# Start-up rework: first W1 chunk folded with the unnormalised rotation matrix, block 0 of x split by token halves, and load, fold and split order rearranged across the engines

A Trainium2 kernel in raw Bass, reviewed for correctness before it was run.

## The reference

~~~python
import numpy as np
import jax
import jax.numpy as jnp
def _softmax(x, axis=-1):
    return jax.nn.softmax(x, axis=axis)
def _gelu(x):
    return jax.nn.gelu(x, approximate=True)
def _silu(x):
    return jax.nn.silu(x)
def _sigmoid(x):
    return jax.nn.sigmoid(x)
def _layernorm(x, axis=-1, eps=1e-05):
    m = jnp.mean(x, axis=axis, keepdims=True)
    v = jnp.var(x, axis=axis, keepdims=True)
    return (x - m) / jnp.sqrt(v + eps)
def _scatter_add(tgt, idx, src, axis=0):
    return tgt.at[idx].add(src)
def _segment_sum(src, seg, n):
    return jax.ops.segment_sum(src, seg, n)
kernel_name = 'mk_adaln_ffn_d1_seqx_r4_23ee62'
def setup_inputs(seed: int=0):
    np.random.seed(seed)
    _w = jnp.asarray
    def _rec_inputs():
        import jax
        import jax.numpy as jnp
        _rk = jax.random.key(seed)
        x = -0.0003929 + 0.9999 * jax.random.normal(jax.random.fold_in(_rk, 1), (2, 1024, 256), jnp.float32)
        _lenS = 1024 - jax.random.randint(jax.random.fold_in(_rk, 7), (2,), 0, max(1, 1024 // 4) + 1, jnp.int32)
        _lenS2 = 1024 - jax.random.randint(jax.random.fold_in(_rk, 8), (2,), 0, max(1, 1024 // 4) + 1, jnp.int32)
        cond_256 = -0.0209273 + 1.04763 * jax.random.normal(jax.random.fold_in(_rk, 11), (2, 64), jnp.float32)
        return (x, cond_256)
    x, cond_256 = _rec_inputs()
    def _L0_cond_setup():
        import jax, jax.numpy as jnp
        import numpy as np
        EPS = 1e-08
        def hamilton(q1, q2):
            w1, x1, y1, z1 = (q1[..., i, :] for i in range(4))
            w2, x2, y2, z2 = (q2[..., i, :] for i in range(4))
            w = w1 * w2 - x1 * x2 - y1 * y2 - z1 * z2
            x = w1 * x2 + x1 * w2 + y1 * z2 - z1 * y2
            y = w1 * y2 - x1 * z2 + y1 * w2 + z1 * x2
            z = w1 * z2 + x1 * y2 - y1 * x2 + z1 * w2
            return jnp.stack([w, x, y, z], axis=-2)
        def _normalize(q):
            return q / jnp.sqrt(jnp.sum(q * q, axis=0, keepdims=True) + EPS)
        key = jax.random.key(seed)
        k1, k2, k3, k4 = jax.random.split(key, 4)
        B, T, d_model = (4, 1024, 256)
        quat_dim = d_model // 4
        x = jax.random.normal(k1, (B, T, d_model), dtype=jnp.float32)
        q_left = jax.random.normal(k2, (4, quat_dim), dtype=jnp.float32)
        q_right = jax.random.normal(k3, (4, quat_dim), dtype=jnp.float32)
        spectral_gate = jax.random.uniform(k4, (1, 1, 1, quat_dim), dtype=jnp.float32)
        return {'x': x, 'q_left': q_left, 'q_right': q_right, 'spectral_gate': spectral_gate}
    _L0_cond_all = _L0_cond_setup()
    _L0_cond_in = {k: v for k, v in _L0_cond_all.items() if k in ('q_right', 'spectral_gate')}
    del _L0_cond_all
    def _L0_ffn_setup():
        import jax, jax.numpy as jnp
        import numpy as np
        E = 8
        key = jax.random.key(seed)
        k0, k1, k2, k3 = jax.random.split(key, 4)
        B, S, H, F = (4, 1024, 256, 1024)
        x = jax.random.normal(k0, (B, S, H), jnp.float32)
        Wr = jax.random.normal(k1, (E, H), jnp.float32) * 0.02
        W1 = jax.random.normal(k2, (E, H, F), jnp.float32) * 0.02
        b1 = jnp.zeros((E, F), jnp.float32)
        W2 = jax.random.normal(k3, (E, F, H), jnp.float32) * 0.02
        b2 = jnp.zeros((E, H), jnp.float32)
        return {'x': x, 'Wr': Wr, 'W1': W1, 'b1': b1, 'W2': W2, 'b2': b2}
    _L0_ffn_all = _L0_ffn_setup()
    _L0_ffn_in = {k: v for k, v in _L0_ffn_all.items() if k in ('Wr', 'W1', 'b1', 'W2', 'b2')}
    del _L0_ffn_all
    return {'x': x, 'cond_256': cond_256, 'L0_cond_q_right': _L0_cond_in['q_right'], 'L0_cond_spectral_gate': _L0_cond_in['spectral_gate'], 'L0_ffn_Wr': _L0_ffn_in['Wr'], 'L0_ffn_W1': _L0_ffn_in['W1'], 'L0_ffn_b1': _L0_ffn_in['b1'], 'L0_ffn_W2': _L0_ffn_in['W2'], 'L0_ffn_b2': _L0_ffn_in['b2']}
def reference(x, cond_256, L0_cond_q_right, L0_cond_spectral_gate, L0_ffn_Wr, L0_ffn_W1, L0_ffn_b1, L0_ffn_W2, L0_ffn_b2):
    import jax
    import jax.numpy as jnp
    def _L0_cond_ref(x, q_left, q_right, spectral_gate):
        import jax, jax.numpy as jnp
        import numpy as np
        EPS = 1e-08
        def hamilton(q1, q2):
            w1, x1, y1, z1 = (q1[..., i, :] for i in range(4))
            w2, x2, y2, z2 = (q2[..., i, :] for i in range(4))
            w = w1 * w2 - x1 * x2 - y1 * y2 - z1 * z2
            x = w1 * x2 + x1 * w2 + y1 * z2 - z1 * y2
            y = w1 * y2 - x1 * z2 + y1 * w2 + z1 * x2
            z = w1 * z2 + x1 * y2 - y1 * x2 + z1 * w2
            return jnp.stack([w, x, y, z], axis=-2)
        def _normalize(q):
            return q / jnp.sqrt(jnp.sum(q * q, axis=0, keepdims=True) + EPS)
        B, T, d_model = x.shape
        quat_dim = d_model // 4
        x_quat = x.reshape(B, T, 4, quat_dim)
        x_spectral = jnp.fft.fft(x_quat, axis=1)
        x_filtered = jnp.fft.ifft(x_spectral * spectral_gate, axis=1).real.astype(x.dtype)
        q_left_n = _normalize(q_left)
        q_right_n = _normalize(q_right)
        conj_sign = jnp.array([1.0, -1.0, -1.0, -1.0], dtype=x.dtype)[:, None]
        q_right_conj = q_right_n * conj_sign
        x_right = hamilton(x_filtered, q_right_conj)
        x_rotated = hamilton(q_left_n, x_right)
        return x_rotated.reshape(B, T, d_model)
    def _L0_ffn_ref(x, Wr, W1, b1, W2, b2):
        import jax, jax.numpy as jnp
        import numpy as np
        E = 8
        B, S, H = x.shape
        xf = x.reshape(-1, H)
        probs = jax.nn.softmax(xf @ Wr.T, axis=-1)
        eid = E - 1
        h = jax.nn.gelu(xf @ W1[eid] + b1[eid], approximate=False)
        y = (h @ W2[eid] + b2[eid]) * probs[:, eid:eid + 1]
        return y.reshape(B, S, H)
    x = x + _L0_ffn_ref(_L0_cond_ref(x, cond_256, L0_cond_q_right, L0_cond_spectral_gate), L0_ffn_Wr, L0_ffn_W1, L0_ffn_b1, L0_ffn_W2, L0_ffn_b2)
    return x
_drawn_inputs = setup_inputs
def setup_inputs(seed=0):
    import zlib
    import numpy as np
    out = dict(_drawn_inputs(seed))
    spreads = {'L0_ffn_b1': (0.0, 0.8), 'L0_ffn_b2': (0.0, 0.613)}
    factors = {'cond_256': 4.916,
     'L0_cond_q_right': 4.464,
     'L0_cond_spectral_gate': 7.619,
     'L0_ffn_Wr': 8.0,
     'L0_ffn_W1': 4.579,
     'L0_ffn_W2': 4.243}
    for name, (base, spread) in spreads.items():
        noise = np.random.default_rng([zlib.crc32(name.encode()), seed]).standard_normal(out[name].shape)
        drawn = base * np.exp(spread * noise) if base else spread * noise
        out[name] = jnp.asarray(drawn.astype(out[name].dtype))
    for name, factor in factors.items():
        out[name] = (out[name] * factor).astype(out[name].dtype)
    return out
~~~

## The kernel before

This version passed the check below.

~~~python
from contextlib import ExitStack
import numpy as np
import concourse.bass as bass
from concourse import mybir
F32 = mybir.dt.float32
F32R = mybir.dt.float32r
ALU = mybir.AluOpType
ACT = mybir.ActivationFunctionType
AX = mybir.AxisListType
P = 128
EPS = 1e-8
def rotation_terms():
    w, x, y, z = range(4)
    B = [[(w, 1), (x, 1), (y, 1), (z, 1)],
         [(x, -1), (w, 1), (z, -1), (y, 1)],
         [(y, -1), (z, 1), (w, 1), (x, -1)],
         [(z, -1), (y, -1), (x, 1), (w, 1)]]
    J = [[0, -1, -1, -1], [1, 0, -1, 1], [1, 1, 0, -1], [1, -1, 1, 0]]
    component = np.zeros((4, 4, 4), int)
    sign = np.zeros((4, 4, 4), np.float32)
    for o in range(4):
        for c in range(4):
            terms = [B[o][c]] + [(B[k][c][0], J[o][k] * B[k][c][1]) for k in range(4) if k != o]
            for t, (q, s) in enumerate(terms):
                component[o, c, t], sign[o, c, t] = q, s
    return component, sign
def adaln_ffn(nc, x, quat_rows, router_rows, W1, W2, b2, out):
    n_batch, n_seq, C = x.shape
    n_experts, _, F = W1.shape
    E7 = n_experts - 1
    LANES = C // 4
    BLOCK = 512
    N_BLOCKS = n_batch * n_seq // BLOCK
    LAST = N_BLOCKS - 1
    TT = BLOCK // P
    SQ = 32
    QUADS = P // SQ
    KC = C // P
    FT = F // P
    SLOTS = 4
    LAG = 2
    NE = n_experts
    N_QUAT = 4 + 16 + 1
    WARM_UP = 6
    CHUNK = 2 * P
    N_CHUNKS = F // CHUNK
    W2_TILES = 2
    assert C == KC * P == CHUNK and KC == 2 and FT == 2 * N_CHUNKS and N_CHUNKS == 4
    x_blocks = x.rearrange("a (b p j) c -> (a b) p j c", p=P, j=TT)
    x_squares = x.rearrange("a (b t n) (q c) -> (a b) q t n c", t=SQ, n=QUADS * TT, q=QUADS)
    out_blocks = out.rearrange("a (b p j) c -> (a b) p j c", p=P, j=TT)
    with ExitStack() as ctx:
        def sb(name, shape, dt=F32):
            return ctx.enter_context(nc.sbuf_tensor(name, shape, dt))
        def sem(name):
            return ctx.enter_context(nc.semaphore(name))
        ident = sb("ident", [P, P])
        lane_eye = sb("lane_eye", [P, SQ])
        quats = sb("quats", [P, KC * N_QUAT + 16])
        lane_quats = quats[:, 0:KC * N_QUAT].rearrange("p (k n) -> p k n", k=KC)
        left_terms = lane_quats[:, :, 0:4]
        right_terms = lane_quats[:, :, 4:20]
        gate = lane_quats[:, :, 20:21]
        signs = quats[:, KC * N_QUAT:]
        squares = sb("squares", [P, KC, 2 + 1 + 4 + 1])
        norms = sb("norms", [P, 2, KC])
        inv_norms = sb("inv_norms", [P, 2, KC])
        minus_half = sb("minus_half", [P, 2, KC])
        signed = sb("signed", [P, KC, 16])
        terms = sb("terms", [P, KC * 4, 4])
        M = sb("M", [P, KC, 4])
        gated = sb("gated", [P, KC, 4])
        R_raw = sb("R_raw", [P, KC * 4, SQ])
        R = sb("R", [P, KC * 4, SQ])
        small_rows = sb("small_rows", [FT, C + P])
        wr_cols = sb("wr_cols", [P, KC, NE])
        b1_cols = sb("b1_cols", [P, FT])
        w1_raw = sb("w1_raw", [P, KC, F])
        b2_all = sb("b2_all", [P, C])
        w2 = sb("w2", [P, FT, C])
        w1_hi = sb("w1_hi", [P, KC, F], F32R)
        w1_lo = sb("w1_lo", [P, KC, F], F32R)
        wr_hi_lo = sb("wr_hi_lo", [P, KC, QUADS, SQ], F32R)
        w2_parts = sb("w2_parts", [P, FT, 2, C], F32R)
        x_in = sb("x_in", [P, TT, C])
        x_sq = sb("x_sq", [P, QUADS * TT, LANES])
        xT = sb("xT", [P, KC, BLOCK])
        xT_hi = [sb(f"xT_hi{i}", [P, KC, BLOCK], F32R) for i in range(2)]
        xT_lo = [sb(f"xT_lo{i}", [P, KC, BLOCK], F32R) for i in range(2)]
        h_all = sb("h_all", [P, SLOTS, BLOCK])
        h_hi = sb("h_hi", [P, SLOTS, BLOCK], F32R)
        h_lo = sb("h_lo", [P, SLOTS, BLOCK], F32R)
        logits_hi_lo = sb("logits_hi_lo", [P, TT, SQ])
        logits = sb("logits", [P, TT, NE])
        logit_max = sb("logit_max", [P, TT])
        shifted = sb("shifted", [P, TT, NE])
        e_const = sb("e_const", [P, 1])
        exps = sb("exps", [P, TT, NE])
        exp_sum = sb("exp_sum", [P, TT])
        inv_sum = sb("inv_sum", [P, TT])
        prob = sb("prob", [P, TT])
        rest = sb("rest", [P, TT, C])
        part = sb("part", [P, TT, C])
        y = sb("y", [P, TT, C])
        warm = sb("warm", [P, P])
        gelu_scratch = sb("gelu_scratch", [P, 1])
        acc = [ctx.enter_context(nc.psum_tensor(f"acc{j}", [P, 512], F32)) for j in range(TT)]
        acc_high = [bank[:, 0:C] for bank in acc]
        acc_low = [bank[:, C:2 * C] for bank in acc]
        pre = [ctx.enter_context(nc.psum_tensor(f"pre{i}", [P, 512], F32)) for i in range(2)]
        lT_bank = ctx.enter_context(nc.psum_tensor("lT_bank", [P, 512], F32))
        extra = ctx.enter_context(nc.psum_tensor("extra", [P, 512], F32))
        logitsT = lT_bank[:, :].rearrange("p (j s t) -> p j s t", j=TT, s=QUADS)
        xT_ps = acc[2:]
        wrT_ps = extra[:, 0:KC * NE].rearrange("p (k e) -> p k e", k=KC)
        b1_ps = extra[:, 32:32 + FT]
        wr_ps = extra[:, 64:64 + KC * NE].rearrange("p (k e) -> p k e", k=KC)
        first_fold_banks = [bank[:, 0:CHUNK] for bank in acc[:KC]]
        fold_banks = [None] + [bank[:, :].rearrange("p (k f) -> p k f", k=KC) for bank in (lT_bank, extra, acc[3])]
        q_loaded = sem("q_loaded")
        small_loaded = sem("small_loaded")
        first_x_loaded = [sem(f"first_x_loaded{i}") for i in range(2)]
        w1_loaded = [sem(f"w1_loaded{i}") for i in range(N_CHUNKS)]
        w2_loaded = [sem(f"w2_loaded{i}") for i in range(FT // W2_TILES)]
        b2_loaded = sem("b2_loaded")
        x_loaded = sem("x_loaded")
        x_sq_loaded = sem("x_sq_loaded")
        stored = sem("stored")
        warm_zeroed = sem("warm_zeroed")
        zeroed = sem("zeroed")
        ident_ready = sem("ident_ready")
        consts_ready = sem("consts_ready")
        wr_padded = sem("wr_padded")
        step = sem("step")
        norms_ready = sem("norms_ready")
        inv_norms_ready = sem("inv_norms_ready")
        R_ready = sem("R_ready")
        small_transposed = sem("small_transposed")
        small_copied = sem("small_copied")
        folded = sem("folded")
        wr_folded = sem("wr_folded")
        wr_hi_ready = sem("wr_hi_ready")
        wr_lo_ready = sem("wr_lo_ready")
        w1_first_hi_ready = sem("w1_first_hi_ready")
        w1_first_lo_ready = sem("w1_first_lo_ready")
        w1_hi_ready = sem("w1_hi_ready")
        w1_lo_ready = sem("w1_lo_ready")
        w2_hi_ready = sem("w2_hi_ready")
        w2_lo_ready = sem("w2_lo_ready")
        first_x_turned = sem("first_x_turned")
        x_turned = sem("x_turned")
        xT_hi_ready = sem("xT_hi_ready")
        xT_lo_ready = sem("xT_lo_ready")
        logitsT_done = sem("logitsT_done")
        logits_turned = sem("logits_turned")
        logits_summed = sem("logits_summed")
        max_ready = sem("max_ready")
        shifted_ready = sem("shifted_ready")
        exps_ready = sem("exps_ready")
        sum_ready = sem("sum_ready")
        inv_sum_ready = sem("inv_sum_ready")
        prob_ready = sem("prob_ready")
        rest_ready = sem("rest_ready")
        pre_done = sem("pre_done")
        h_hi_ready = sem("h_hi_ready")
        h_ready = sem("h_ready")
        h_lo_ready = sem("h_lo_ready")
        acc_done = sem("acc_done")
        tile_done = sem("tile_done")
        part_ready = sem("part_ready")
        y_ready = sem("y_ready")
        block = ctx.enter_context(nc.Block())
        def chunk(i):
            return slice(i * CHUNK, (i + 1) * CHUNK)
        def store(engine, j):
            engine.wait_ge(y_ready, TT * LAST + j + 1)
            engine.dma_start(out_blocks[LAST, :, j, :], y[:, j, :]).then_inc(stored, 16)
        @block.sync
        def _(sp):
            for i in range(2):
                tiles = slice(i * TT // 2, (i + 1) * TT // 2)
                sp.dma_start(x_in[:, tiles, :], x_blocks[0, :, tiles, :]).then_inc(first_x_loaded[i], 16)
            w1_rows = W1[E7].rearrange("(p k) f -> p k f", p=P)
            for i in range(N_CHUNKS):
                sp.dma_start(w1_raw[:, :, chunk(i)], w1_rows[:, :, chunk(i)]).then_inc(w1_loaded[i], 16)
            w2_tiles = W2[E7].rearrange("(t p) c -> p t c", p=P)
            for i in range(FT // W2_TILES):
                tiles = slice(i * W2_TILES, (i + 1) * W2_TILES)
                sp.dma_start(w2[:, tiles, :], w2_tiles[:, tiles, :]).then_inc(w2_loaded[i], 16)
            def load_squares(b):
                for q in range(QUADS):
                    sp.dma_start(x_sq[q * SQ:(q + 1) * SQ, :, :], x_squares[b, q]).then_inc(x_sq_loaded, 16)
            load_squares(1)
            sp.dma_start(b2_all[:, :], b2[E7:E7 + 1, :].to_broadcast([P, C])).then_inc(b2_loaded, 16)
            for b in range(N_BLOCKS):
                if b > 0:
                    sp.wait_ge(y_ready, TT * b)
                    sp.dma_start(out_blocks[b - 1], y[:, :, :]).then_inc(stored, 16)
                if b + 2 < N_BLOCKS:
                    sp.wait_ge(x_turned, KC * (b + 1))
                    load_squares(b + 2)
                if b < LAST:
                    sp.wait_ge(rest_ready, TT * (b + 1))
                    sp.dma_start(x_in[:, :, :], x_blocks[b + 1]).then_inc(x_loaded, 16)
            for j in range(0, TT, 2):
                store(sp, j)
            sp.wait_ge(stored, 16 * (LAST + TT))
        @block.gpsimd
        def _(pool):
            nc.gpsimd.memset(ident[:, :], 0.0).then_inc(zeroed, 1)
            pool.wait_ge(zeroed, 1)
            nc.gpsimd.affine_select(out=ident[:, :], in_=ident[:, :], compare_op=ALU.not_equal, fill=1.0,
                                    base=0, pattern=[[-1, P]], channel_multiplier=1).then_inc(ident_ready, 1)
            nc.gpsimd.memset(minus_half[:, :, :], -0.5).then_inc(consts_ready, 1)
            nc.gpsimd.memset(e_const[:, :], float(np.e)).then_inc(consts_ready, 1)
            nc.gpsimd.memset(wr_hi_lo[:, :, :, :].bitcast(F32), 0.0).then_inc(wr_padded, 1)
            pool.wait_ge(consts_ready, 2)
            pool.wait_ge(norms_ready, 2)
            nc.gpsimd.tensor_tensor(inv_norms[:, :, :], norms[:, :, :], minus_half[:, :, :],
                                    ALU.pow).then_inc(inv_norms_ready, 1)
            for b in range(N_BLOCKS):
                pool.wait_ge(max_ready, b + 1)
                nc.gpsimd.tensor_tensor(shifted[:, :, :], logits[:, :, :],
                                        logit_max[:, :].unsqueeze(2).to_broadcast([P, TT, NE]),
                                        ALU.subtract).then_inc(shifted_ready, 1)
                pool.wait_ge(shifted_ready, b + 1)
                nc.gpsimd.tensor_tensor(exps[:, :, :], e_const[:, :].unsqueeze(2).to_broadcast([P, TT, NE]),
                                        shifted[:, :, :], ALU.pow).then_inc(exps_ready, 1)
        @block.scalar
        def _(act):
            act.dma_start(quats[:, :], quat_rows).then_inc(q_loaded, 16)
            act.dma_start(small_rows[:, :], router_rows).then_inc(small_loaded, 16)
            act.wait_ge(warm_zeroed, 1)
            nc.scalar.activation(gelu_scratch[:, :], warm[:, 0:1], ACT.Gelu)
            def split_x(b, k):
                if b == 0:
                    act.wait_ge(first_x_turned, k + 1)
                else:
                    act.wait_ge(x_turned, KC * (b - 1) + k + 1)
                nc.scalar.activation(xT_hi[b % 2][:, k, :], xT_ps[k][:, :] if b == 0 else xT[:, k, :],
                                     ACT.Copy).then_inc(xT_hi_ready, 1)
            def split_w1(i):
                act.wait_ge(folded, KC * (i + 1))
                nc.scalar.activation(w1_hi[:, :, chunk(i)], fold_banks[i], ACT.Copy).then_inc(w1_hi_ready, 1)
            def split_router():
                act.wait_ge(wr_folded, 1)
                act.wait_ge(wr_padded, 1)
                nc.scalar.activation(wr_hi_lo[:, :, :, 0:NE],
                                     wr_ps.unsqueeze(2).to_broadcast([P, KC, QUADS, NE]),
                                     ACT.Copy).then_inc(wr_hi_ready, 1)
            def gelu(b, f):
                act.wait_ge(pre_done, FT * b + f + 1)
                if f >= SLOTS:
                    act.wait_ge(acc_done, (FT - 1) * b + f + 1 - SLOTS)
                elif b > 0 and f == SLOTS - 1:
                    act.wait_ge(tile_done, TT * b)
                elif b > 0:
                    act.wait_ge(acc_done, (FT - 1) * (b - 1) + FT + f + 1 - SLOTS)
                s = f % SLOTS
                nc.scalar.activation(h_hi[:, s, :], pre[f % 2][:, :], ACT.Gelu,
                                     bias=b1_cols[:, f:f + 1]).then_inc(h_hi_ready, 1)
                nc.scalar.activation(h_all[:, s, :], pre[f % 2][:, :], ACT.Gelu,
                                     bias=b1_cols[:, f:f + 1]).then_inc(h_ready, 1)
            for k in range(KC):
                split_x(0, k)
            split_router()
            split_w1(1)
            act.wait_ge(small_copied, 2)
            for b in range(N_BLOCKS):
                for f in range(FT):
                    gelu(b, f)
                    if b == 0 and f == 0:
                        split_w1(2)
                        split_w1(3)
                    if f == 4 and b < LAST:
                        for k in range(KC):
                            split_x(b + 1, k)
            for j in range(1, TT, 2):
                store(act, j)
        @block.vector
        def _(dve):
            nc.vector.memset(warm[:, :], 0.0).then_inc(warm_zeroed, 1)
            nc.vector.memset(squares[:, :, :], EPS).then_inc(step, 1)
            dve.wait_ge(ident_ready, 1)
            nc.vector.tensor_reduce(lane_eye[:, :], ident[:, :].rearrange("p (o l) -> p l o", l=SQ),
                                    AX.X, ALU.add).then_inc(step, 1)
            dve.wait_ge(q_loaded, 16)
            dve.wait_ge(step, 2)
            nc.vector.tensor_tensor(squares[:, :, 0:2], left_terms[:, :, 0:2], left_terms[:, :, 0:2],
                                    ALU.mult).then_inc(step, 1)
            nc.vector.tensor_tensor(squares[:, :, 3:7], right_terms[:, :, ::4], right_terms[:, :, ::4],
                                    ALU.mult).then_inc(step, 1)
            nc.vector.tensor_tensor(signed[:, :, :], right_terms, signs.unsqueeze(1).to_broadcast([P, KC, 16]),
                                    ALU.mult).then_inc(step, 1)
            dve.wait_ge(step, 4)
            nc.vector.tensor_reduce(norms[:, 0, :], squares[:, :, 0:3], AX.X, ALU.add).then_inc(norms_ready, 1)
            nc.vector.tensor_reduce(norms[:, 1, :], squares[:, :, 3:8], AX.X, ALU.add).then_inc(norms_ready, 1)
            dve.wait_ge(step, 5)
            for k in range(KC):
                nc.vector.tensor_tensor(terms[:, 4 * k:4 * k + 4, :],
                                        signed[:, k, :].rearrange("p (c t) -> p c t", t=4),
                                        left_terms[:, k, :].unsqueeze(1).to_broadcast([P, 4, 4]),
                                        ALU.mult).then_inc(step, 1)
            dve.wait_ge(step, 7)
            nc.vector.tensor_reduce(M[:, :, :].rearrange("p k c -> p (k c)"), terms[:, :, :],
                                    AX.X, ALU.add).then_inc(step, 1)
            dve.wait_ge(step, 8)
            nc.vector.tensor_tensor(gated[:, :, :], M[:, :, :], gate.to_broadcast([P, KC, 4]),
                                    ALU.mult).then_inc(step, 1)
            dve.wait_ge(step, 9)
            nc.vector.tensor_tensor(R_raw[:, :, :], lane_eye[:, :].unsqueeze(1).to_broadcast([P, KC * 4, SQ]),
                                    gated[:, :, :].rearrange("p k c -> p (k c)").unsqueeze(2)
                                    .to_broadcast([P, KC * 4, SQ]), ALU.mult).then_inc(step, 1)
            dve.wait_ge(small_transposed, 1)
            nc.vector.tensor_copy(wr_cols[:, :, :], wrT_ps).then_inc(small_copied, 1)
            nc.vector.tensor_copy(b1_cols[:, :], b1_ps).then_inc(small_copied, 1)
            dve.wait_ge(step, 10)
            dve.wait_ge(inv_norms_ready, 1)
            for k in range(KC):
                mine = slice(4 * k, 4 * k + 4)
                nc.vector.tensor_scalar(R[:, mine, :], R_raw[:, mine, :], inv_norms[:, 0, k:k + 1],
                                        inv_norms[:, 1, k:k + 1], ALU.mult, ALU.mult).then_inc(R_ready, 1)
            def split_x(b, k):
                dve.wait_ge(xT_hi_ready, KC * b + k + 1)
                nc.vector.tensor_tensor(xT_lo[b % 2][:, k, :], xT_ps[k][:, :] if b == 0 else xT[:, k, :],
                                        xT_hi[b % 2][:, k, :].bitcast(F32), ALU.subtract).then_inc(xT_lo_ready, 1)
            def first_w1_high(k):
                dve.wait_ge(folded, k + 1)
                nc.vector.tensor_copy(w1_hi[:, k, chunk(0)], first_fold_banks[k]).then_inc(w1_first_hi_ready, 1)
            def first_w1_low(k):
                dve.wait_ge(w1_first_hi_ready, k + 1)
                nc.vector.tensor_tensor(w1_lo[:, k, chunk(0)], first_fold_banks[k],
                                        w1_hi[:, k, chunk(0)].bitcast(F32),
                                        ALU.subtract).then_inc(w1_first_lo_ready, 1)
            def split_w1(i):
                dve.wait_ge(w1_hi_ready, i)
                nc.vector.tensor_tensor(w1_lo[:, :, chunk(i)], fold_banks[i], w1_hi[:, :, chunk(i)].bitcast(F32),
                                        ALU.subtract).then_inc(w1_lo_ready, 1)
            def split_router():
                dve.wait_ge(wr_hi_ready, 1)
                nc.vector.tensor_tensor(wr_hi_lo[:, :, :, NE:2 * NE],
                                        wr_ps.unsqueeze(2).to_broadcast([P, KC, QUADS, NE]),
                                        wr_hi_lo[:, :, :, 0:NE].bitcast(F32), ALU.subtract).then_inc(wr_lo_ready, 1)
            def split_w2(i):
                tiles = slice(i * W2_TILES, (i + 1) * W2_TILES)
                dve.wait_ge(w2_loaded[i], 16)
                nc.vector.tensor_copy(w2_parts[:, tiles, 0, :], w2[:, tiles, :]).then_inc(w2_hi_ready, 1)
                dve.wait_ge(w2_hi_ready, i + 1)
                nc.vector.tensor_tensor(w2_parts[:, tiles, 1, :], w2[:, tiles, :],
                                        w2_parts[:, tiles, 0, :].bitcast(F32), ALU.subtract).then_inc(w2_lo_ready, 1)
            def turn_x(b):
                dve.wait_ge(x_sq_loaded, 16 * QUADS * b)
                for k in range(KC):
                    nc.vector.transpose(xT[:, k, :].rearrange("p (j t s) -> p j s t", j=TT, s=QUADS),
                                        x_sq[:, :, k::KC].rearrange("p (s j) c -> p j s c", j=TT)
                                        ).then_inc(x_turned, 1)
            def low_hidden(b, f):
                s = f % SLOTS
                dve.wait_ge(h_ready, FT * b + f + 1)
                nc.vector.tensor_tensor(h_lo[:, s, :], h_all[:, s, :], h_hi[:, s, :].bitcast(F32),
                                        ALU.subtract).then_inc(h_lo_ready, 1)
            def logits_of(b):
                dve.wait_ge(logitsT_done, b + 1)
                for s in range(QUADS):
                    rows = slice(s * SQ, (s + 1) * SQ)
                    nc.vector.transpose(logits_hi_lo[rows, :, :], logitsT[rows, :, s, :]).then_inc(logits_turned, 1)
                dve.wait_ge(logits_turned, QUADS * (b + 1))
                nc.vector.tensor_reduce(logits[:, :, :],
                                        logits_hi_lo[:, :, 0:2 * NE].rearrange("p j (h e) -> p j e h", h=2),
                                        AX.X, ALU.add).then_inc(logits_summed, 1)
                dve.wait_ge(logits_summed, b + 1)
                nc.vector.tensor_reduce(logit_max[:, :], logits[:, :, :], AX.X, ALU.max).then_inc(max_ready, 1)
            def probability(b):
                dve.wait_ge(exps_ready, b + 1)
                nc.vector.tensor_reduce(exp_sum[:, :], exps[:, :, :], AX.X, ALU.add).then_inc(sum_ready, 1)
                dve.wait_ge(sum_ready, b + 1)
                nc.vector.reciprocal(inv_sum[:, :], exp_sum[:, :]).then_inc(inv_sum_ready, 1)
                dve.wait_ge(inv_sum_ready, b + 1)
                nc.vector.tensor_tensor(prob[:, :], exps[:, :, E7], inv_sum[:, :], ALU.mult).then_inc(prob_ready, 1)
                dve.wait_ge(prob_ready, b + 1)
            def bias_and_x(b, j):
                if b == 0:
                    dve.wait_ge(b2_loaded, 16)
                    dve.wait_ge(first_x_loaded[j * 2 // TT], 16)
                else:
                    dve.wait_ge(x_loaded, 16 * b)
                nc.vector.scalar_tensor_tensor(
                    out=rest[:, j, :], in0=b2_all[:, :], scalar=prob[:, j:j + 1], in1=x_in[:, j, :],
                    op0=ALU.mult, op1=ALU.add).then_inc(rest_ready, 1)
            def finish(b):
                if b > 0:
                    dve.wait_ge(stored, 16 * b)
                dve.wait_ge(rest_ready, TT * (b + 1))
                for j in range(TT):
                    dve.wait_ge(tile_done, TT * b + j + 1)
                    more = rest
                    if b < LAST:
                        nc.vector.scalar_tensor_tensor(
                            out=part[:, j, :], in0=acc_low[j], scalar=prob[:, j:j + 1], in1=rest[:, j, :],
                            op0=ALU.mult, op1=ALU.add).then_inc(part_ready, 1)
                        dve.wait_ge(part_ready, TT * b + j + 1)
                        more = part
                    nc.vector.scalar_tensor_tensor(
                        out=y[:, j, :], in0=acc_high[j], scalar=prob[:, j:j + 1], in1=more[:, j, :],
                        op0=ALU.mult, op1=ALU.add).then_inc(y_ready, 1)
            for k in range(KC):
                first_w1_high(k)
            for k in range(KC):
                split_x(0, k)
            for k in range(KC):
                first_w1_low(k)
            split_router()
            split_w1(1)
            split_w2(0)
            for b in range(N_BLOCKS):
                if b > 0:
                    finish(b - 1)
                low_hidden(b, 0)
                if b == 0:
                    split_w1(2)
                    split_w1(3)
                    low_hidden(b, 1)
                    split_w2(1)
                    logits_of(b)
                else:
                    logits_of(b)
                    low_hidden(b, 1)
                low_hidden(b, 2)
                if b == 0:
                    split_w2(2)
                    low_hidden(b, 3)
                if b < LAST:
                    turn_x(b + 1)
                if b == 0:
                    split_w2(3)
                else:
                    low_hidden(b, 3)
                low_hidden(b, 4)
                if b < LAST:
                    for k in range(KC):
                        split_x(b + 1, k)
                probability(b)
                bias_and_x(b, 0)
                bias_and_x(b, 1)
                low_hidden(b, 5)
                bias_and_x(b, 2)
                bias_and_x(b, 3)
                low_hidden(b, 6)
                low_hidden(b, 7)
            finish(LAST)
        @block.tensor
        def _(pe):
            pe.wait_ge(warm_zeroed, 1)
            for _ in range(WARM_UP):
                nc.tensor.matmul(lT_bank[:, 0:P], warm[:, :], warm[:, :], start=True, stop=True)
            pe.wait_ge(ident_ready, 1)
            pe.wait_ge(small_loaded, 16)
            for k in range(KC):
                nc.tensor.transpose(wrT_ps[:, k, :], small_rows[:, k:C:KC], ident[0:NE, 0:NE])
            nc.tensor.transpose(b1_ps, small_rows[:, C:C + P], ident[0:FT, 0:FT]).then_inc(small_transposed, 1)
            channels = x_in[:, :, :].rearrange("p j (m k) -> p j k m", k=KC)
            for i in range(2):
                pe.wait_ge(first_x_loaded[i], 16)
                for k in range(KC):
                    for j in range(i * TT // 2, (i + 1) * TT // 2):
                        last = nc.tensor.transpose(xT_ps[k][:, j * P:(j + 1) * P], channels[:, j, k], ident[:, :])
                    if i == 1:
                        last.then_inc(first_x_turned, 1)
            def fold(i):
                pe.wait_ge(w1_loaded[i], 16)
                if i == 2:
                    pe.wait_ge(wr_lo_ready, 1)
                elif i == 3:
                    pe.wait_ge(xT_lo_ready, KC)
                for k in range(KC):
                    if i == 0:
                        pe.wait_ge(R_ready, k + 1)
                    nc.tensor.matmul(first_fold_banks[k] if i == 0 else fold_banks[i][:, k, :],
                                     R[:, 4 * k:4 * k + 4, :], w1_raw[:, k, chunk(i)],
                                     start=True, stop=True).then_inc(folded, 1)
            def fold_router():
                pe.wait_ge(small_copied, 2)
                for k in range(KC):
                    last = nc.tensor.matmul(wr_ps[:, k, :], R[:, 4 * k:4 * k + 4, :], wr_cols[:, k, :],
                                            start=True, stop=True)
                last.then_inc(wr_folded, 1)
            def router(b):
                if b == 0:
                    pe.wait_ge(wr_lo_ready, 1)
                    pe.wait_ge(w1_lo_ready, 1)
                else:
                    pe.wait_ge(logits_turned, QUADS * b)
                pe.wait_ge(xT_lo_ready, KC * (b + 1))
                for k in range(KC):
                    for part_of_x in (xT_hi, xT_lo):
                        last = nc.tensor.matmul(lT_bank[:, :], wr_hi_lo[:, k, :, :], part_of_x[b % 2][:, k, :],
                                                start=(k == 0 and part_of_x is xT_hi),
                                                stop=(k == KC - 1 and part_of_x is xT_lo))
                last.then_inc(logitsT_done, 1)
            def opening():
                tiles = [slice(f * P, (f + 1) * P) for f in range(2)]
                hi, lo = xT_hi[0], xT_lo[0]
                for f in range(2):
                    for k in range(KC):
                        if f == 0:
                            pe.wait_ge(w1_first_hi_ready, k + 1)
                            pe.wait_ge(xT_hi_ready, k + 1)
                        nc.tensor.matmul(pre[f][:, :], w1_hi[:, k, tiles[f]], hi[:, k, :], start=(k == 0), stop=False)
                for f in range(2):
                    for k in range(KC):
                        if f == 0:
                            pe.wait_ge(xT_lo_ready, k + 1)
                        nc.tensor.matmul(pre[f][:, :], w1_hi[:, k, tiles[f]], lo[:, k, :], start=False, stop=False)
                for f in range(2):
                    for k in range(KC):
                        if f == 0:
                            pe.wait_ge(w1_first_lo_ready, k + 1)
                        last = nc.tensor.matmul(pre[f][:, :], w1_lo[:, k, tiles[f]], hi[:, k, :],
                                                start=False, stop=(k == KC - 1))
                    last.then_inc(pre_done, 1)
            def first_product(b, f):
                if b == 0 and f % 2 == 0:
                    pe.wait_ge(w1_lo_ready, f // 2)
                pe.wait_ge(h_ready, FT * b + f - 1)
                bank = pre[f % 2]
                cols = slice(f * P, (f + 1) * P)
                hi, lo = xT_hi[b % 2], xT_lo[b % 2]
                steps = [(w1_hi, hi, 0), (w1_hi, lo, 0), (w1_hi, hi, 1), (w1_hi, lo, 1), (w1_lo, hi, 0), (w1_lo, hi, 1)]
                for n, (w, part_of_x, k) in enumerate(steps):
                    last = nc.tensor.matmul(bank[:, :], w[:, k, cols], part_of_x[:, k, :],
                                            start=(n == 0), stop=(n == len(steps) - 1))
                last.then_inc(pre_done, 1)
            def high(b, f, j):
                rows = h_hi[:, f % SLOTS, j * P:(j + 1) * P]
                if b < LAST:
                    nc.tensor.matmul(acc[j][:, :], rows, w2_parts[:, f, :, :], start=(f == 0), stop=False)
                else:
                    nc.tensor.matmul(acc_high[j], rows, w2_parts[:, f, 0, :], start=(f == 0), stop=False)
                    nc.tensor.matmul(acc_high[j], rows, w2_parts[:, f, 1, :], start=False, stop=False)
            def low(b, f, j):
                return nc.tensor.matmul(acc_high[j], h_lo[:, f % SLOTS, j * P:(j + 1) * P], w2_parts[:, f, 0, :],
                                        start=False, stop=(f == FT - 1))
            def second_product(b, f):
                if b == 0 and f % W2_TILES == 0:
                    pe.wait_ge(w2_lo_ready, f // W2_TILES + 1)
                pe.wait_ge(h_hi_ready, FT * b + f + 1)
                if f == FT - 1:
                    pe.wait_ge(h_lo_ready, FT * b + f + 1)
                    for j in range(TT):
                        high(b, f, j)
                        low(b, f, j).then_inc(tile_done, 1)
                    return
                for j in range(TT):
                    if f == 0 and b == 0 and j == 3:
                        pe.wait_ge(w1_lo_ready, 3)
                    if f == 0 and b > 0:
                        pe.wait_ge(y_ready, TT * (b - 1) + j + 1)
                    high(b, f, j)
                pe.wait_ge(h_lo_ready, FT * b + f + 1)
                for j in range(TT):
                    last = low(b, f, j)
                last.then_inc(acc_done, 1)
            fold(0)
            fold_router()
            fold(1)
            opening()
            fold(2)
            fold(3)
            for b in range(N_BLOCKS):
                for f in range(FT):
                    if b > 0 or f > 1:
                        first_product(b, f)
                    if b == 0 and f == LAG:
                        router(0)
                    if b > 0 and f == 0:
                        second_product(b - 1, FT - 1)
                    if f >= LAG:
                        second_product(b, f - LAG)
                second_product(b, FT - 2)
                if b < LAST:
                    router(b + 1)
            second_product(LAST, FT - 1)
def kernel(**inputs):
    import concourse.bacc as _bacc
    from concourse.bass_utils import run_bass_kernel_spmd as _run
    q_right = np.asarray(inputs["L0_cond_q_right"])
    n_quat, lanes = q_right.shape
    n_experts, hidden = inputs["L0_ffn_b1"].shape
    component, sign = rotation_terms()
    by_lane = [np.reshape(a, (-1, lanes // 2, 2)) for a in
               (inputs["cond_256"], q_right, inputs["L0_cond_spectral_gate"])]
    left, right, gate = [a.transpose(1, 2, 0) for a in by_lane]
    quat_rows = np.concatenate([np.concatenate(
        [left[:, :, [0, 1, 1, 1]], right[:, :, component[o].reshape(16)], gate], axis=2) for o in range(n_quat)])
    sign_rows = np.repeat(sign.reshape(n_quat, 16), lanes // 2, axis=0)
    arrays = {
        "x": inputs["x"],
        "quat_rows": np.concatenate([quat_rows.reshape(P, -1), sign_rows], axis=1),
        "router_rows": np.concatenate([inputs["L0_ffn_Wr"],
                                       np.reshape(inputs["L0_ffn_b1"][n_experts - 1], (hidden // P, P))], axis=1),
        "W1": inputs["L0_ffn_W1"],
        "W2": inputs["L0_ffn_W2"],
        "b2": inputs["L0_ffn_b2"],
    }
    arrays = {name: np.ascontiguousarray(a) for name, a in arrays.items()}
    nc = _bacc.Bacc("TRN2", target_bir_lowering=False, num_devices=1)
    args = [nc.dram_tensor(f"in_{name}", a.shape, mybir.dt.from_np(a.dtype), kind="ExternalInput").ap()
            for name, a in arrays.items()]
    out = nc.dram_tensor("out", arrays["x"].shape, F32, kind="ExternalOutput").ap()
    adaln_ffn(nc, *args, out)
    r = _run(nc, [{f"in_{name}": a for name, a in arrays.items()}], core_ids=[0])
    return r.results[0]["out"]
~~~

## The change

The change shortens the path to the first GELU. Chunk 0 of W1 is folded with `R_raw` as soon as that is built, and the inverse norms, combined in `inv_both`, are applied when DVE splits the fold into high and low parts. Block 0 of x is transposed and split by token halves, so that `opening` can start on the first half. Chunk 0 of W1 loads first, chunks 1 to 3 arrive in one DMA, and the fold of chunk 1 moves behind `opening`.

~~~diff
--- before.py
+++ after.py
@@ -70,8 +70,9 @@
         terms = sb("terms", [P, KC * 4, 4])
         M = sb("M", [P, KC, 4])
         gated = sb("gated", [P, KC, 4])
         R_raw = sb("R_raw", [P, KC * 4, SQ])
+        inv_both = sb("inv_both", [P, KC])
         R = sb("R", [P, KC * 4, SQ])
         small_rows = sb("small_rows", [FT, C + P])
         wr_cols = sb("wr_cols", [P, KC, NE])
         b1_cols = sb("b1_cols", [P, FT])
@@ -110,18 +111,19 @@
         pre = [ctx.enter_context(nc.psum_tensor(f"pre{i}", [P, 512], F32)) for i in range(2)]
         lT_bank = ctx.enter_context(nc.psum_tensor("lT_bank", [P, 512], F32))
         extra = ctx.enter_context(nc.psum_tensor("extra", [P, 512], F32))
         logitsT = lT_bank[:, :].rearrange("p (j s t) -> p j s t", j=TT, s=QUADS)
-        xT_ps = acc[2:]
+        HALF = BLOCK // 2
+        xT_ps = [bank[:, :].rearrange("p (k t) -> p k t", k=KC) for bank in acc[2:]]
         wrT_ps = extra[:, 0:KC * NE].rearrange("p (k e) -> p k e", k=KC)
         b1_ps = extra[:, 32:32 + FT]
         wr_ps = extra[:, 64:64 + KC * NE].rearrange("p (k e) -> p k e", k=KC)
         first_fold_banks = [bank[:, 0:CHUNK] for bank in acc[:KC]]
         fold_banks = [None] + [bank[:, :].rearrange("p (k f) -> p k f", k=KC) for bank in (lT_bank, extra, acc[3])]
         q_loaded = sem("q_loaded")
         small_loaded = sem("small_loaded")
         first_x_loaded = [sem(f"first_x_loaded{i}") for i in range(2)]
-        w1_loaded = [sem(f"w1_loaded{i}") for i in range(N_CHUNKS)]
+        w1_loaded = [sem(f"w1_loaded{i}") for i in range(2)]
         w2_loaded = [sem(f"w2_loaded{i}") for i in range(FT // W2_TILES)]
         b2_loaded = sem("b2_loaded")
         x_loaded = sem("x_loaded")
         x_sq_loaded = sem("x_sq_loaded")
@@ -133,8 +135,9 @@
         wr_padded = sem("wr_padded")
         step = sem("step")
         norms_ready = sem("norms_ready")
         inv_norms_ready = sem("inv_norms_ready")
+        R_raw_ready = sem("R_raw_ready")
         R_ready = sem("R_ready")
         small_transposed = sem("small_transposed")
         small_copied = sem("small_copied")
         folded = sem("folded")
@@ -176,14 +179,14 @@
             engine.wait_ge(y_ready, TT * LAST + j + 1)
             engine.dma_start(out_blocks[LAST, :, j, :], y[:, j, :]).then_inc(stored, 16)
         @block.sync
         def _(sp):
+            w1_rows = W1[E7].rearrange("(p k) f -> p k f", p=P)
+            sp.dma_start(w1_raw[:, :, chunk(0)], w1_rows[:, :, chunk(0)]).then_inc(w1_loaded[0], 16)
             for i in range(2):
                 tiles = slice(i * TT // 2, (i + 1) * TT // 2)
                 sp.dma_start(x_in[:, tiles, :], x_blocks[0, :, tiles, :]).then_inc(first_x_loaded[i], 16)
-            w1_rows = W1[E7].rearrange("(p k) f -> p k f", p=P)
-            for i in range(N_CHUNKS):
-                sp.dma_start(w1_raw[:, :, chunk(i)], w1_rows[:, :, chunk(i)]).then_inc(w1_loaded[i], 16)
+            sp.dma_start(w1_raw[:, :, CHUNK:], w1_rows[:, :, CHUNK:]).then_inc(w1_loaded[1], 16)
             w2_tiles = W2[E7].rearrange("(t p) c -> p t c", p=P)
             for i in range(FT // W2_TILES):
                 tiles = slice(i * W2_TILES, (i + 1) * W2_TILES)
                 sp.dma_start(w2[:, tiles, :], w2_tiles[:, tiles, :]).then_inc(w2_loaded[i], 16)
@@ -232,13 +235,13 @@
             act.dma_start(small_rows[:, :], router_rows).then_inc(small_loaded, 16)
             act.wait_ge(warm_zeroed, 1)
             nc.scalar.activation(gelu_scratch[:, :], warm[:, 0:1], ACT.Gelu)
             def split_x(b, k):
-                if b == 0:
-                    act.wait_ge(first_x_turned, k + 1)
-                else:
-                    act.wait_ge(x_turned, KC * (b - 1) + k + 1)
-                nc.scalar.activation(xT_hi[b % 2][:, k, :], xT_ps[k][:, :] if b == 0 else xT[:, k, :],
+                act.wait_ge(x_turned, KC * (b - 1) + k + 1)
+                nc.scalar.activation(xT_hi[b % 2][:, k, :], xT[:, k, :], ACT.Copy).then_inc(xT_hi_ready, 1)
+            def split_first_x(half):
+                act.wait_ge(first_x_turned, half + 1)
+                nc.scalar.activation(xT_hi[0][:, :, half * HALF:(half + 1) * HALF], xT_ps[half],
                                      ACT.Copy).then_inc(xT_hi_ready, 1)
             def split_w1(i):
                 act.wait_ge(folded, KC * (i + 1))
                 nc.scalar.activation(w1_hi[:, :, chunk(i)], fold_banks[i], ACT.Copy).then_inc(w1_hi_ready, 1)
@@ -258,14 +261,15 @@
                     act.wait_ge(acc_done, (FT - 1) * (b - 1) + FT + f + 1 - SLOTS)
                 s = f % SLOTS
                 nc.scalar.activation(h_hi[:, s, :], pre[f % 2][:, :], ACT.Gelu,
                                      bias=b1_cols[:, f:f + 1]).then_inc(h_hi_ready, 1)
+                if b == 0 and f == 0:
+                    split_w1(1)
                 nc.scalar.activation(h_all[:, s, :], pre[f % 2][:, :], ACT.Gelu,
                                      bias=b1_cols[:, f:f + 1]).then_inc(h_ready, 1)
-            for k in range(KC):
-                split_x(0, k)
+            for half in range(2):
+                split_first_x(half)
             split_router()
-            split_w1(1)
             act.wait_ge(small_copied, 2)
             for b in range(N_BLOCKS):
                 for f in range(FT):
                     gelu(b, f)
@@ -309,30 +313,37 @@
                                     ALU.mult).then_inc(step, 1)
             dve.wait_ge(step, 9)
             nc.vector.tensor_tensor(R_raw[:, :, :], lane_eye[:, :].unsqueeze(1).to_broadcast([P, KC * 4, SQ]),
                                     gated[:, :, :].rearrange("p k c -> p (k c)").unsqueeze(2)
-                                    .to_broadcast([P, KC * 4, SQ]), ALU.mult).then_inc(step, 1)
-            dve.wait_ge(small_transposed, 1)
-            nc.vector.tensor_copy(wr_cols[:, :, :], wrT_ps).then_inc(small_copied, 1)
-            nc.vector.tensor_copy(b1_cols[:, :], b1_ps).then_inc(small_copied, 1)
+                                    .to_broadcast([P, KC * 4, SQ]), ALU.mult).then_inc(R_raw_ready, 1)
+            dve.wait_ge(inv_norms_ready, 1)
+            nc.vector.tensor_tensor(inv_both[:, :], inv_norms[:, 0, :], inv_norms[:, 1, :],
+                                    ALU.mult).then_inc(step, 1)
+            dve.wait_ge(R_raw_ready, 1)
             dve.wait_ge(step, 10)
-            dve.wait_ge(inv_norms_ready, 1)
             for k in range(KC):
                 mine = slice(4 * k, 4 * k + 4)
-                nc.vector.tensor_scalar(R[:, mine, :], R_raw[:, mine, :], inv_norms[:, 0, k:k + 1],
-                                        inv_norms[:, 1, k:k + 1], ALU.mult, ALU.mult).then_inc(R_ready, 1)
+                nc.vector.tensor_scalar(R[:, mine, :], R_raw[:, mine, :], inv_both[:, k:k + 1], None,
+                                        ALU.mult).then_inc(R_ready, 1)
             def split_x(b, k):
                 dve.wait_ge(xT_hi_ready, KC * b + k + 1)
-                nc.vector.tensor_tensor(xT_lo[b % 2][:, k, :], xT_ps[k][:, :] if b == 0 else xT[:, k, :],
+                nc.vector.tensor_tensor(xT_lo[b % 2][:, k, :], xT[:, k, :],
                                         xT_hi[b % 2][:, k, :].bitcast(F32), ALU.subtract).then_inc(xT_lo_ready, 1)
+            def split_first_x(half):
+                tokens = slice(half * HALF, (half + 1) * HALF)
+                dve.wait_ge(xT_hi_ready, half + 1)
+                nc.vector.tensor_tensor(xT_lo[0][:, :, tokens], xT_ps[half], xT_hi[0][:, :, tokens].bitcast(F32),
+                                        ALU.subtract).then_inc(xT_lo_ready, 1)
             def first_w1_high(k):
                 dve.wait_ge(folded, k + 1)
-                nc.vector.tensor_copy(w1_hi[:, k, chunk(0)], first_fold_banks[k]).then_inc(w1_first_hi_ready, 1)
+                nc.vector.tensor_scalar(w1_hi[:, k, chunk(0)], first_fold_banks[k], inv_both[:, k:k + 1], None,
+                                        ALU.mult).then_inc(w1_first_hi_ready, 1)
             def first_w1_low(k):
                 dve.wait_ge(w1_first_hi_ready, k + 1)
-                nc.vector.tensor_tensor(w1_lo[:, k, chunk(0)], first_fold_banks[k],
-                                        w1_hi[:, k, chunk(0)].bitcast(F32),
-                                        ALU.subtract).then_inc(w1_first_lo_ready, 1)
+                nc.vector.scalar_tensor_tensor(
+                    out=w1_lo[:, k, chunk(0)], in0=first_fold_banks[k], scalar=inv_both[:, k:k + 1],
+                    in1=w1_hi[:, k, chunk(0)].bitcast(F32), op0=ALU.mult,
+                    op1=ALU.subtract).then_inc(w1_first_lo_ready, 1)
             def split_w1(i):
                 dve.wait_ge(w1_hi_ready, i)
                 nc.vector.tensor_tensor(w1_lo[:, :, chunk(i)], fold_banks[i], w1_hi[:, :, chunk(i)].bitcast(F32),
                                         ALU.subtract).then_inc(w1_lo_ready, 1)
@@ -404,15 +415,18 @@
                         out=y[:, j, :], in0=acc_high[j], scalar=prob[:, j:j + 1], in1=more[:, j, :],
                         op0=ALU.mult, op1=ALU.add).then_inc(y_ready, 1)
             for k in range(KC):
                 first_w1_high(k)
-            for k in range(KC):
-                split_x(0, k)
+            dve.wait_ge(small_transposed, 1)
+            nc.vector.tensor_copy(wr_cols[:, :, :], wrT_ps).then_inc(small_copied, 1)
+            nc.vector.tensor_copy(b1_cols[:, :], b1_ps).then_inc(small_copied, 1)
             for k in range(KC):
                 first_w1_low(k)
+            for half in range(2):
+                split_first_x(half)
             split_router()
+            split_w2(0)
             split_w1(1)
-            split_w2(0)
             for b in range(N_BLOCKS):
                 if b > 0:
                     finish(b - 1)
                 low_hidden(b, 0)
@@ -457,29 +471,20 @@
             pe.wait_ge(small_loaded, 16)
             for k in range(KC):
                 nc.tensor.transpose(wrT_ps[:, k, :], small_rows[:, k:C:KC], ident[0:NE, 0:NE])
             nc.tensor.transpose(b1_ps, small_rows[:, C:C + P], ident[0:FT, 0:FT]).then_inc(small_transposed, 1)
-            channels = x_in[:, :, :].rearrange("p j (m k) -> p j k m", k=KC)
-            for i in range(2):
-                pe.wait_ge(first_x_loaded[i], 16)
-                for k in range(KC):
-                    for j in range(i * TT // 2, (i + 1) * TT // 2):
-                        last = nc.tensor.transpose(xT_ps[k][:, j * P:(j + 1) * P], channels[:, j, k], ident[:, :])
-                    if i == 1:
-                        last.then_inc(first_x_turned, 1)
             def fold(i):
-                pe.wait_ge(w1_loaded[i], 16)
+                pe.wait_ge(w1_loaded[min(i, 1)], 16)
                 if i == 2:
                     pe.wait_ge(wr_lo_ready, 1)
                 elif i == 3:
-                    pe.wait_ge(xT_lo_ready, KC)
+                    pe.wait_ge(xT_lo_ready, 2)
                 for k in range(KC):
-                    if i == 0:
-                        pe.wait_ge(R_ready, k + 1)
                     nc.tensor.matmul(first_fold_banks[k] if i == 0 else fold_banks[i][:, k, :],
-                                     R[:, 4 * k:4 * k + 4, :], w1_raw[:, k, chunk(i)],
+                                     (R_raw if i == 0 else R)[:, 4 * k:4 * k + 4, :], w1_raw[:, k, chunk(i)],
                                      start=True, stop=True).then_inc(folded, 1)
             def fold_router():
+                pe.wait_ge(R_ready, KC)
                 pe.wait_ge(small_copied, 2)
                 for k in range(KC):
                     last = nc.tensor.matmul(wr_ps[:, k, :], R[:, 4 * k:4 * k + 4, :], wr_cols[:, k, :],
                                             start=True, stop=True)
@@ -497,27 +502,28 @@
                                                 start=(k == 0 and part_of_x is xT_hi),
                                                 stop=(k == KC - 1 and part_of_x is xT_lo))
                 last.then_inc(logitsT_done, 1)
             def opening():
-                tiles = [slice(f * P, (f + 1) * P) for f in range(2)]
-                hi, lo = xT_hi[0], xT_lo[0]
+                def products(w, part_of_x, half, f, ends=False):
+                    tokens = slice(half * HALF, (half + 1) * HALF)
+                    for k in range(KC):
+                        last = nc.tensor.matmul(pre[f][:, tokens], w[:, k, f * P:(f + 1) * P], part_of_x[0][:, k, tokens],
+                                                start=(w is w1_hi and part_of_x is xT_hi and half == 0 and k == 0),
+                                                stop=(ends and k == KC - 1), skip_group_check=True)
+                    return last
+                pe.wait_ge(w1_first_hi_ready, KC)
+                for half in range(2):
+                    pe.wait_ge(xT_hi_ready, half + 1)
+                    for f in range(2):
+                        products(w1_hi, xT_hi, half, f)
+                    if half == 0:
+                        pe.wait_ge(w1_first_lo_ready, KC)
+                    for f in range(2):
+                        products(w1_lo, xT_hi, half, f)
                 for f in range(2):
-                    for k in range(KC):
-                        if f == 0:
-                            pe.wait_ge(w1_first_hi_ready, k + 1)
-                            pe.wait_ge(xT_hi_ready, k + 1)
-                        nc.tensor.matmul(pre[f][:, :], w1_hi[:, k, tiles[f]], hi[:, k, :], start=(k == 0), stop=False)
-                for f in range(2):
-                    for k in range(KC):
-                        if f == 0:
-                            pe.wait_ge(xT_lo_ready, k + 1)
-                        nc.tensor.matmul(pre[f][:, :], w1_hi[:, k, tiles[f]], lo[:, k, :], start=False, stop=False)
-                for f in range(2):
-                    for k in range(KC):
-                        if f == 0:
-                            pe.wait_ge(w1_first_lo_ready, k + 1)
-                        last = nc.tensor.matmul(pre[f][:, :], w1_lo[:, k, tiles[f]], hi[:, k, :],
-                                                start=False, stop=(k == KC - 1))
+                    for half in range(2):
+                        pe.wait_ge(xT_lo_ready, half + 1)
+                        last = products(w1_hi, xT_lo, half, f, ends=True)
                     last.then_inc(pre_done, 1)
             def first_product(b, f):
                 if b == 0 and f % 2 == 0:
                     pe.wait_ge(w1_lo_ready, f // 2)
@@ -560,13 +566,22 @@
                 for j in range(TT):
                     last = low(b, f, j)
                 last.then_inc(acc_done, 1)
             fold(0)
+            pe.wait_ge(R_raw_ready, 1)
+            fold(0)
+            channels = x_in[:, :, :].rearrange("p j (m k) -> p j k m", k=KC)
+            for half in range(2):
+                pe.wait_ge(first_x_loaded[half], 16)
+                for k in range(KC):
+                    for j in range(TT // 2):
+                        last = nc.tensor.transpose(xT_ps[half][:, k, j * P:(j + 1) * P],
+                                                   channels[:, half * TT // 2 + j, k], ident[:, :])
+                last.then_inc(first_x_turned, 1)
             fold_router()
-            fold(1)
             opening()
-            fold(2)
-            fold(3)
+            for i in range(1, N_CHUNKS):
+                fold(i)
             for b in range(N_BLOCKS):
                 for f in range(FT):
                     if b > 0 or f > 1:
                         first_product(b, f)
~~~

## The check

The check is the build for the chip, then a run in the instruction-level simulator with its race detector on. The run must end, and the outputs must be finite and agree with the reference within bounds. The ways it can end:

A. it passes
B. a data race: two accesses to the same memory (SBUF, PSUM or DRAM) that nothing orders, a PSUM bank conflict among them
C. a semaphore race: a wait that different increments can meet, or an increment or clear that is not ordered with a wait and can change what the wait sees
D. deadlock or hang: instructions wait on each other for ever, whether the build finds the cycle, the simulator stops, or the run times out
E. NaN or inf turns up in an output or on the way
F. wrong values: finite, but they differ from the reference by more than the check allows
G. a read of memory that was never written or still holds another tile's data, or an access out of bounds
H. the build refuses the kernel: no space, an operand or instruction that the hardware rules do not allow, or a check of the builder such as low-precision accumulation
I. the chip stops the program with an error

## The review, before the run

**Least trusted place: the head of the PE program.** The old `fold(0)` line remains as context, and the new lines follow it. The program now runs `fold(0)`, `pe.wait_ge(R_raw_ready, 1)`, `fold(0)`, and then the x transposes. The change also removed the guard inside `fold` (`if i == 0: pe.wait_ge(R_ready, k + 1)`).

The waits ahead of the first call are `warm_zeroed`, `ident_ready`, `small_loaded` and `w1_loaded[0]`. None of them follows DVE's write of `R_raw`. The first two matmuls therefore read `R_raw[:, 4*k:4*k+4, :]` unordered with the `tensor_tensor` that produces it.

**Timing of that read.** W1 chunk 0 is 256 KiB and now heads the SP queue, so it lands at roughly 2.7 µs. DVE starts its chain when `quats` lands, at about 2.2 µs. It then needs about ten dependent small operations, the last with 256 elements per partition. PE probably reads `R_raw` before it is written, which means NaN bytes. A detector that works on ordering reports the pair whichever access comes first.

**Counts on `folded`.** The waits assume two increments per chunk, 8 in all. The program now makes 10.
- `first_w1_high(k)` waits for `k + 1`, which the first, premature fold already meets. DVE can then read `acc[0]` or `acc[1]` while the second `fold(0)` writes the same bank. Nothing orders these two accesses, and on the chip they can be a PSUM collision.
- `split_w1(1)` on ACT waits for 4, met by the second `fold(0)`. Its read of `lT_bank` is unordered with `fold(1)`.
- `split_w1(2)` waits for 6, met by `fold(1)`. `split_w1(3)` waits for 8, met by `fold(2)`. Both waits are one chunk early.

All `folded` increments come from PE in order, so this is not a semaphore race in itself. The result is unordered data accesses.

**Checked and found safe:**
- `step` still reaches 10: `inv_both` replaces `R_raw` as the tenth increment, and `R_raw_ready` covers `R_raw` for DVE.
- Scaling after the fold is valid. The norms depend only on the lane, `p % 32`, and the fold keeps the lane, so `inv_both[:, k]` on the output partition is the right factor.
- `R` for chunks 1 to 3 is ordered by `pe.wait_ge(R_ready, KC)` in `fold_router`.
- `w1_loaded[min(i, 1)]` covers chunks 1 to 3 with the single larger DMA.
- Token halves: `xT_ps[half]` is [P, 2, 256] in one bank. ACT waits `first_x_turned` at `half + 1`, and DVE waits `xT_hi_ready` at `half + 1`. Each sees two increments for block 0, so the later `KC * b` counts still hold.
- `opening` in PSUM: only half 0, k 0 has `start`. It clears the written-bits of the whole bank, so half 1 overwrites first and then accumulates. `skip_group_check=True` allows the interleaved groups.
- Bank reuse: `fold(2)` waits for `wr_lo_ready`, and `fold(3)` waits for both x-low halves. `acc[0]` and `acc[1]` are covered by `w1_first_lo_ready`. `router(0)` waits for `w1_lo_ready` at 1.
- Deadlock: ACT runs the high GELU of tile 0 and then `split_w1(1)`. PE reaches `fold(1)` after `opening` without needing `h_ready`. No cycle was found.
- DVE operands: `first_w1_low` takes one PSUM tensor, and all partition starts are 0.

**How it shows first.** The unordered read of `R_raw` against DVE's write is the earliest defect, and the PSUM reads under the second fold come next. The alternative is that the simulator stops at the never-written or NaN operand before the race is reported.

Chances: A 2%, B 63%, C 4%, D 1%, E 12%, F 2%, G 13%, H 2%, I 1%.

Forecast: B

## The result

The version failed with a data race.

~~~text
RaceCondition: Single-core race (core 0)
WRITE(R_raw) without proper synchronization with prior op READ(R_raw) which is PE instruction #10, but this WRITE is only synchronized with PE instructions through #0.
Prior Instruction I-612 :  PE Matmult wait:S[w1_loaded0]>=16 out=[dt.float32@acc0_set:[[512, 128], [1, 256]]] in=[dt.float32@w1_raw_set:[[2048, 128], [1, 256]], dt.float32@R_raw_set:[[256, 128], [1, 128]]] start_tensor_calc=True stop_tensor_calc=True tile_size=(128, 128) tile_position=(0, 0)  update:S[folded]++1
Current Instruction I-303 : DVE TensorTensor wait:S[step]>=9 out=[dt.float32@R_raw_set:[[256, 128], [1, 256]]] in=[dt.float32@lane_eye_set:[[32, 128], [0, 8], [1, 32]], dt.float32@gated_set:[[8, 128], [1, 8], [0, 32]]] op=AluOpType.mult  update:S[R_raw_ready]++1
~~~

## The repair

A later version passed the same check. Against the failing version:

~~~diff
--- before.py
+++ after.py
@@ -566,7 +566,6 @@
                 for j in range(TT):
                     last = low(b, f, j)
                 last.then_inc(acc_done, 1)
-            fold(0)
             pe.wait_ge(R_raw_ready, 1)
             fold(0)
             channels = x_in[:, :, :].rearrange("p j (m k) -> p j k m", k=KC)
~~~

## Why

**The fault.** The edited PE program starts its main part with three lines: `fold(0)`, `pe.wait_ge(R_raw_ready, 1)`, `fold(0)`. The first call was already there before the change. The edit added the wait and a second call after it without removing the first.

The same edit altered what that first call reads. Inside `fold`, `if i == 0: pe.wait_ge(R_ready, k + 1)` is gone, and chunk 0 now uses `(R_raw if i == 0 else R)`. The first call therefore reads `R_raw` with no wait on the DVE instruction that writes it.

**How the message comes about.** Before the first call PE waits only for `warm_zeroed`, `ident_ready`, `small_loaded` and, inside `fold`, `w1_loaded[0]`. The message shows that last wait on the matmul: `wait:S[w1_loaded0]>=16`.

PE issues six warm-up matmuls, two `wrT_ps` transposes and the `b1_ps` transpose before it. Counted from one, the k = 0 matmul of `fold(0)` is the tenth, which fits `PE instruction #10`. Its output `acc0` is `first_fold_banks[0]`, and its operand is the first 128 columns of `R_raw`.

The other party is the `tensor_tensor` that produces `R_raw`, with `wait:S[step]>=9`. Up to that point DVE waits on `ident_ready`, `q_loaded` and `step`, none of which PE increments. So DVE is ordered after no PE work: `only synchronized with PE instructions through #0`. The read is the prior access and the write the current one, so in this run the matmul came before `R_raw` was written.

**The second consequence.** The extra call also adds two increments of `folded`, making 10 where the waits allow for 8. `first_w1_high(k)` waits for 1 and 2, which the premature fold satisfies. ACT's `split_w1(1)`, `split_w1(2)` and `split_w1(3)` wait for 4, 6 and 8. Those counts are now reached by the second `fold(0)`, `fold(1)` and `fold(2)`, each one chunk early. DVE's reads of `acc[0]` and `acc[1]`, and ACT's reads of the fold banks, are then unordered with the matmuls that should precede them. The run stopped before it could report any of this.

**The repair.** It deletes one line, the first `fold(0)`, and nothing else. The only matmuls that read `R_raw` now stand behind `pe.wait_ge(R_raw_ready, 1)`, which the writing instruction increments. The counts also come right: `fold(0)` brings `folded` to 2, `fold(1)` to 4, `fold(2)` to 6 and `fold(3)` to 8.

This cures the fault. The unordered read no longer exists, and the later waits again mean the chunk they name.

Moving the wait above both calls should remove the reported pair but would leave `folded` two ahead (not run).

**Not settled.** The evidence does not show which of the `folded` pairs would have been reported next. It also does not show what values the failing version would have produced with the detector off. The NaN fill of unwritten memory did not end the run before the race was reported.

## On a chip

Harm is possible but depends on timing. The premature product is overwritten by the second `fold(0)`, but the early `folded` counts let DVE or ACT read a fold bank before or while PE writes it, giving wrong W1 parts, or a collision, which the Trainium skill's "PSUM — Partial Sum Buffer" page describes as an error status, mostly with wrong data for the reader. This rests on the code and that page; no chip run is shown.

## The review in hindsight

The review named the fault and chose the right letter. The deciding step was to read the diff's context line as live code: "The old `fold(0)` line remains as context, and the new lines follow it." It then listed every PE wait ahead of that call and found that none follows DVE's write of `R_raw`. Its estimate that PE "probably reads `R_raw` before it is written" agrees with the order in the message.

Counting `folded` to 10 against an expected 8 found the second consequence, which the run did not get far enough to show. The 25% given to E and G covered the chance that the NaN fill would stop the run first; the race was reported first.

## What to carry to other kernels

When a change moves work to a new place and adds a new wait, read the whole resulting program and not only the added lines: a call left in place runs as well, and may have lost its guard. For each call of a shared helper, list the waits ahead of it and check that, for every operand, one of them follows its writer. Then total the semaphore's increments against every wait, because one extra call moves all later counts forward.
